# A change to a kernel

A Trainium2 kernel in raw Bass. Each change is traced through the code before it is run; then its result is given, and at the end why.

## The inputs

The reference program's inputs, by name, type and shape:

~~~text
x: float32 [16, 256, 256]
ctx_1024: float32 [16, 256, 256]
L0_xattn_Wq: float32 [256, 256]
L0_xattn_bq: float32 [256]
L0_xattn_Wk: float32 [256, 256]
L0_xattn_bk: float32 [256]
L0_xattn_Wv: float32 [256, 256]
L0_xattn_bv: float32 [256]
L0_xattn_Wo: float32 [256, 256]
L0_xattn_bo: float32 [256]
L0_ffn_w_gate: float32 [704, 256]
L0_ffn_w_up: float32 [704, 256]
L0_ffn_w_down: float32 [256, 704]
L1_ffn_router_weight: float32 [256, 8]
L1_ffn_w1: float32 [8, 256, 704]
L1_ffn_w2: float32 [8, 352, 256]
~~~

## The kernel

This version passes the check below. Parts that the changes do not touch are left out, as marked.

~~~python
from contextlib import ExitStack
import numpy as np
import concourse.bass as bass
from concourse import mybir
F32 = mybir.dt.float32
BF16 = mybir.dt.bfloat16
I32 = mybir.dt.int32
ALU = mybir.AluOpType
ACT = mybir.ActivationFunctionType
X = mybir.AxisListType.X
P = 128
B, S, D = 16, 256, 256
CH = D // P
TT = S // P
NT = B * TT
FF = 704
HALF = FF // 2
FCH = -(-FF // P)
# ... lines 19 to 71 left out
def allocators(nc, ctx):
    def sb(name, shape, dt=F32):
        return ctx.enter_context(nc.sbuf_tensor(name, shape, dt))
    def psum(name, shape, dt=F32):
        return ctx.enter_context(nc.psum_tensor(name, shape, dt))
    def sem(name):
        return ctx.enter_context(nc.semaphore(name))
    return sb, psum, sem
def stage_weights(nc, k, w):
    with ExitStack() as ctx:
        sb, psum, sem = allocators(nc, ctx)
# ... lines 83 to 88 left out
        ps = psum("ps_w", [P, 8, 512])
        loaded, ids, pe_done, evac, wide_ready = (sem(n) for n in ("w_loaded", "ids", "w_pe", "w_evac", "w_wide"))
        NLOAD = 4 + 3 * CH + 1
        with nc.Block() as block:
            @block.sync
            def _(sp):
# ... lines 95 to 100 left out
                full = (FCH - 1) * P
                for j, m in enumerate(("gate", "up")):
                    sp.dma_start(k.gu[:, j, 0:FCH - 1], w[m][0:full].rearrange("(c p) i -> p c i", p=P)).then_inc(k.ffn_loaded, 16)
                    sp.dma_start(k.gu[0:FF - full, j, FCH - 1], w[m][full:FF]).then_inc(k.ffn_loaded, 16)
                sp.dma_start(k.dn[:], w["down"].rearrange("(c p) f -> p c f", p=P)).then_inc(k.ffn_loaded, 16)
# ... lines 106 to 125 left out
            def _(dve):
                nc.vector.memset(k.gu[FF - (FCH - 1) * P:, :, FCH - 1], 0.0)
# ... lines 128 to 180 left out
def stage_correlate(nc, k, x, ctx_in, ctx_heads, lag_rows, ctx_vo, k_parts):
    with ExitStack() as ctx:
        sb, psum, sem = allocators(nc, ctx)
# ... lines 184 to 199 left out
        ps_x = psum("a_ps_x", [P, CH, S])
        ps_c = psum("a_ps_c", [P, CH, S])
        ps_g = psum("a_ps_g", [P, CH, S])
        ps_y = psum("a_ps_y", [P, 512])
        ps_v = psum("a_ps_v", [P, TT, D])
# ... lines 205 to 390 left out
def stage_lags(nc, k, lag_rows, mix_rows):
    with ExitStack() as ctx:
        sb, psum, sem = allocators(nc, ctx)
# ... lines 394 to 409 left out
        ps_m = psum("l_ps_m", [B, 512])
        ps_a = psum("l_ps_a", [1, 512])
        ps_b = psum("l_ps_b", [B, 512])
        loaded, lag_ready, pe_done, mean_ready, sel_ready, z_ready, e_ready, w_ready, stored, stretched, settled = (
            sem("l_" + n) for n in ("loaded", "lag", "pe", "mean", "sel", "z", "e", "w", "stored", "stretched", "settled"))
        work = [fp4_work(sb, f"l4{p}", FCH * D // BLK) for p in range(2)]
        matrices = [(k.gu[:, j].rearrange("p c (g k) -> p (c g) k", k=BLK), FCH * D // BLK) for j in range(2)]
# ... lines 417 to 449 left out
            @block.scalar
            def _(act):
                act.wait_ge(z_ready, 1)
                nc.scalar.activation(e[:], z[:], ACT.Exp, bias=peak[:], accum_out=total[:]).then_inc(e_ready, 1)
            @block.vector
            def _(dve):
                dve.wait_ge(k.ffn_loaded, 16 * 5)
                for j, (m, groups) in enumerate(matrices):
                    after(dve, settled, j - 1)
                    fp4_stretch(nc, dve, m, groups, work[j % 2]).then_inc(stretched, 1)
                dve.wait_ge(pe_done, 1)
                nc.vector.tensor_scalar(mean[:], ps_m[:, 0:S], 1.0 / D, None, ALU.mult).then_inc(mean_ready, 1)
                dve.wait_ge(pe_done, 2)
                nc.vector.tensor_scalar(allmean[:], ps_a[:, 0:S], 1.0 / B, None, ALU.mult)
                dve.drain()
                nc.vector.max(top[:], allmean[:])
                dve.drain()
                nc.vector.max_index(where[:], top[:], allmean[:])
                dve.drain()
                nc.vector.tensor_copy(wheref[:], where[:])
                dve.wait_ge(lag_ready, 1)
                dve.drain()
                for j in range(TOP_LAGS):
                    nc.vector.tensor_scalar(hit[:, j], lag[:], wheref[:, j:j + 1], None, ALU.is_equal)
                dve.drain()
                nc.vector.tensor_reduce(sel[:], hit[:].rearrange("p j s -> p s j"), X, ALU.add).then_inc(sel_ready, 1)
                dve.wait_ge(pe_done, 3)
                nc.vector.tensor_scalar(mask[:], ps_b[:, 0:S], -1.0, BIG, ALU.add, ALU.mult)
                nc.vector.tensor_tensor(z[:], mean[:], ps_b[:, 0:S], ALU.mult)
                dve.drain()
                nc.vector.tensor_tensor(z[:], z[:], mask[:], ALU.add)
                dve.drain()
                nc.vector.tensor_reduce(peak[:], z[:], X, ALU.max, negate=True).then_inc(z_ready, 1)
                dve.wait_ge(e_ready, 1)
                nc.vector.reciprocal(inv[:], total[:])
                dve.drain()
                nc.vector.tensor_scalar(twice[:, 0], e[:], inv[:], None, ALU.mult)
                nc.vector.tensor_scalar(twice[:, 1], e[:], inv[:], None, ALU.mult)
                dve.drain()
                nc.vector.memset(top[:], 0.0).then_inc(w_ready, 1)
def quant_head(nc, dve, src, groups, amax, scale, inv, val, unit):
    n = src.shape[0]
    nc.vector.tensor_reduce(amax, src, X, ALU.max, apply_absolute_value=True)
    dve.drain()
    nc.vector.tensor_scalar(scale, amax, 1.0 / 6.0, 1e-12, ALU.mult, ALU.max)
    dve.drain()
    nc.vector.reciprocal(inv, scale)
    dve.drain()
    nc.vector.scalar_tensor_tensor(out=val, in0=src, scalar=TIES_DOWN, in1=inv.unsqueeze(2).to_broadcast([n, groups, BLK]),
                                   op0=ALU.mult, op1=ALU.mult)
    dve.drain()
    nc.vector.tensor_scalar(unit.bitcast(I32), val.bitcast(I32), EXPONENT, None, ALU.bitwise_and)
    dve.drain()
    return nc.vector.tensor_scalar(unit, unit, 1.0, ROUND_HALF, ALU.max, ALU.mult)
def stage_mix_ffn(nc, k, x, ctx_vo, mix_rows):
    with ExitStack() as ctx:
        sb, psum, sem = allocators(nc, ctx)
        GX, GH = TT * D // BLK, FF // BLK
        xt = sb("b_x", [P, 2, TT, D])
        vo = sb("b_vo", [P, 2, TT, D])
        mix = sb("b_mix", [P, 2, TT, S])
        stats = sb("b_stats", [P, TT, 6])
        moments = sb("b_moments", [P, TT, 2])
        spread = sb("b_spread", [P, TT])
        rstd = sb("b_rstd", [P, 2, TT])
        shift = sb("b_shift", [P, 2, TT])
        xn = sb("b_xn", [P, 2, TT, D])
        x_amax, x_scale, x_inv = (sb("b_" + n, [P, GX]) for n in ("amax", "scale", "inv"))
        x_val, x_unit, x_tmp = (sb("b_" + n, [P, GX, BLK]) for n in ("val", "unit", "tmp"))
        xq = sb("b_xq", [P, TT, D])
        qT = sb("b_qT", [P, 2, TT, CH, P])
        sg = sb("f_sg", [P, 2, 2, HALF])
        h = sb("f_h", [P, FF])
        h_amax, h_inv = (sb("f_" + n, [P, GH]) for n in ("amax", "inv"))
        h_scale = sb("f_scale", [P, 2, GH])
        h_val, h_unit = (sb("f_" + n, [P, 2, GH, BLK]) for n in ("val", "unit"))
        h_tmp = sb("f_tmp", [P, GH, BLK])
        hq = sb("f_hq", [P, 2, FF])
        hqT = sb("f_hqT", [P, FCH, P])
        o_stats = sb("f_stats", [P, 6])
# ... lines 530 to 536 stand in the diff
        ps_w = ps_h[:].rearrange("p (a b) n -> p a (b n)", a=2)
        ld = [sem("b_ld0"), sem("b_ld1")]
        (mix_done, x1_ready, var_ready, rstd_ready, shift_ready, xn_ready, x_stretched, xq_ready, xt_done, qT_ready) = (
            sem("b_" + n) for n in ("mix_done", "x1", "var", "rstd", "shift", "xn", "stretched", "xq", "xt_done", "qT"))
        (gate_done, h_done, silu_done, h_free, stretched, hq_ready, t_done, t_out, d_done, x2_ready) = (
            sem("f_" + n) for n in ("gate", "h_done", "silu", "h_free", "stretched", "hq", "t_done", "t_out",
                                    "d_done", "x2"))
        w_turned, w_out = sem("b_w_turned"), sem("b_w_out")
        CHUNKS = 3 * CH
        groups = lambda a: a.rearrange("p t (g k) -> p (t g) k", k=BLK)
        hgroups = lambda a: a.rearrange("p (g k) -> p g k", k=BLK)
        bank = lambda f: ps_t[:, f // 4, f % 4]
        xr = lambda n: k.xr[:, bass.ds(n * TT, TT)]
        row = lambda m: k.xr[:, bass.ds(m, 1)].rearrange("p t d -> p (t d)")
        def has(index, limit):
            return not isinstance(index, int) or 0 <= index < limit
        def steps(eng, step):
            for n in range(-3, 1):
                step(n, n // 2, n % 2)
            with eng.Fori(0, (B - 4) // 2) as i:
                step(i * 2 + 1, i, 1)
                step(i * 2 + 2, i + 1, 0)
            for n in range(B - 3, B):
                step(n, n // 2, n % 2)
        with nc.Block() as block:
            @block.sync
            def _(sp):
                def load(n, p):
                    after(sp, x1_ready, n - 1)
                    sp.dma_start(xt[:, p], x[bass.ds(n, 1)].rearrange("b (t p) d -> p (b t) d", p=P)).then_inc(ld[p], 16)
                    sp.dma_start(vo[:, p], ctx_vo[bass.ds(n, 1)].rearrange("b (t p) d -> p (b t) d", p=P)).then_inc(ld[p], 16)
                    sp.dma_start(mix[:, p], bass.AP(tensor=mix_rows.tensor, offset=n * (2 * S) + 1,
                                                    ap=[[1, P], [P, TT], [1, S]])).then_inc(ld[p], 16)
                for n in range(2):
                    load(n, n)
                with sp.Fori(0, B // 2 - 1) as i:
                    for p in range(2):
                        load(i * 2 + 2 + p, p)
            @block.gpsimd
            def _(pool):
                def rstd_of(n, p):
                    pool.wait_ge(var_ready, n + 1)
                    after(pool, xn_ready, n - 1)
                    pool.sem_inc(k.taken, 1)
                    nc.gpsimd.tensor_scalar(spread[:], moments[:, :, 1], EPS, None, ALU.add)
                    pool.drain()
                    nc.gpsimd.tensor_tensor(rstd[:, p], spread[:], k.neghalf[:, 0:TT], ALU.pow).then_inc(rstd_ready, 1)
                def settle_x(n):
                    pool.wait_ge(x_stretched, n + 1)
                    after(pool, xt_done, n)
                    nc.gpsimd.tensor_tensor(x_val[:], x_tmp[:], x_unit[:], ALU.subtract)
                    pool.drain()
                    nc.gpsimd.tensor_tensor(groups(xq[:]), x_val[:], x_scale[:].unsqueeze(2).to_broadcast([P, GX, BLK]),
                                            ALU.mult).then_inc(xq_ready, 1)
                def settle(m, q):
                    pool.wait_ge(stretched, m + 1)
                    after(pool, t_done, m - 1)
                    nc.gpsimd.tensor_tensor(h_tmp[:], h_val[:, q], h_unit[:, q], ALU.add)
                    pool.drain()
                    nc.gpsimd.tensor_tensor(h_val[:, q], h_tmp[:], h_unit[:, q], ALU.subtract)
                    pool.drain()
                    nc.gpsimd.tensor_tensor(hgroups(hq[:, q]), h_val[:, q],
                                            h_scale[:, q].unsqueeze(2).to_broadcast([P, GH, BLK]), ALU.mult).then_inc(hq_ready, 1)
                def step(n, i, p):
                    if has(n + 2, B):
                        settle_x(n + 2)
                    if has(2 * n + 2, NT):
                        settle(2 * n + 2, 0)
                    if has(n + 3, B):
                        rstd_of(n + 3, 1 - p)
                    if has(2 * n + 3, NT):
                        settle(2 * n + 3, 1)
                steps(pool, step)
            @block.scalar
            def _(act):
                def weights():
                    for r in range(CHUNKS):
                        act.wait_ge(w_turned, r + 1)
                        which, c = divmod(r, CH)
                        if which < 2:
                            nc.scalar.activation(k.guT[:, c, which * FF:(which + 1) * FF], ps_w[:, r % 2, 0:FF], ACT.Copy).then_inc(w_out, 1)
                        else:
                            src = ps_w[:, r % 2, 0:FCH * P].rearrange("p (f h) -> p f h", f=FCH)
                            nc.scalar.activation(k.dnT[:, 0:FCH - 1, c * P:(c + 1) * P], src[:, 0:FCH - 1], ACT.Copy)
                            nc.scalar.activation(k.dnT[0:P // 2, FCH - 1, c * P:(c + 1) * P], src[0:P // 2, FCH - 1],
                                                 ACT.Copy).then_inc(w_out, 1)
                def normed(n, p):
                    act.wait_ge(shift_ready, n + 1)
                    after(act, x_stretched, n - 1)
                    for t in range(TT):
                        m = nc.scalar.activation(xn[:, p, t], row(n * TT + t), ACT.Identity, bias=shift[:, p, t:t + 1],
                                                 scale=rstd[:, p, t:t + 1])
                    m.then_inc(xn_ready, 1)
                def turned(n, p):
                    act.wait_ge(xt_done, n + 1)
                    after(act, h_done, 2 * n - 2)
                    nc.scalar.activation(qT[:, p], ps_x, ACT.Copy).then_inc(qT_ready, 1)
                def hidden_turned(m):
                    act.wait_ge(t_done, m + 1)
                    after(act, d_done, m)
                    nc.scalar.activation(hqT[:, 0:FCH - 1], ps_t[:].rearrange("p a b k -> p (a b) k")[:, 0:FCH - 1], ACT.Copy)
                    nc.scalar.activation(hqT[0:P // 2, FCH - 1], bank(FCH - 1)[0:P // 2], ACT.Copy).then_inc(t_out, 1)
                def silu(m, q):
                    act.wait_ge(gate_done, m + 1)
                    after(act, h_free, m - 1)
                    nc.scalar.activation(sg[:, q], ps_h[:, 0:2, 0:HALF], ACT.Silu).then_inc(silu_done, 1)
                def step(n, i, p):
                    if has(2 * n, NT):
                        hidden_turned(2 * n)
                    if has(2 * n + 3, NT):
                        silu(2 * n + 3, 1)
                    if has(n + 2, B):
                        turned(n + 2, p)
                    if has(2 * n + 1, NT):
                        hidden_turned(2 * n + 1)
                    if has(2 * n + 4, NT):
                        silu(2 * n + 4, 0)
                    if has(n + 3, B):
                        normed(n + 3, 1 - p)
                weights()
                steps(act, step)
            @block.vector
            def _(dve):
                def add(n, i, p):
                    dve.wait_ge(ld[p % 2], (i + p // 2) * 48 + 48)
                    dve.wait_ge(mix_done, n + 1)
                    nc.vector.tensor_tensor(xr(n), ps_o, xt[:, p % 2], ALU.add).then_inc(x1_ready, 1)
                    dve.drain()
                    for t in range(TT):
                        nc.vector.bn_stats(stats[:, t:t + 1].rearrange("p t s -> p (t s)"), row(n * TT + t))
                    dve.drain()
                    for t in range(TT):
                        m = nc.vector.bn_aggr(moments[:, t], stats[:, t])
                    m.then_inc(var_ready, 1)
                def shift_of(n, p):
                    dve.wait_ge(rstd_ready, n + 1)
                    nc.vector.scalar_tensor_tensor(out=shift[:, p], in0=moments[:, :, 0], scalar=-1.0, in1=rstd[:, p],
                                                   op0=ALU.mult, op1=ALU.mult).then_inc(shift_ready, 1)
                def quant_x(n, p):
                    dve.wait_ge(xn_ready, n + 1)
                    after(dve, xq_ready, n)
                    quant_head(nc, dve, groups(xn[:, p]), GX, x_amax[:], x_scale[:], x_inv[:], x_val[:], x_unit[:])
                    dve.drain()
                    nc.vector.tensor_tensor(x_tmp[:], x_val[:], x_unit[:], ALU.add).then_inc(x_stretched, 1)
                def hidden(m, q):
                    dve.wait_ge(silu_done, m + 1)
                    dve.wait_ge(h_done, m + 1)
                    nc.vector.tensor_tensor(h[:].rearrange("p (a n) -> p a n", a=2), sg[:, q], ps_h[:, 2:4, 0:HALF],
                                            ALU.mult).then_inc(h_free, 1)
                def quant_h(m, q):
                    dve.drain()
# ... lines 688 to 696 stand in the diff
                    nc.vector.bn_aggr(o_moments[:], o_stats[:])
                    dve.drain()
                    nc.vector.tensor_copy(k.mv[:, bass.ds(m, 1)].rearrange("p t s -> p (t s)"), o_moments[:])
                def step(n, i, p):
# ... lines 701 to 707 stand in the diff
                        add(n + 3, i + 1, p + 1)
                    if has(2 * n + 3, NT):
                        quant_h(2 * n + 3, 1)
# ... lines 711 to 723 stand in the diff
                def mixed(n, i, p):
                    pe.wait_ge(ld[p % 2], (i + p // 2) * 48 + 48)
                    after(pe, qT_ready, n - 1)
                    after(pe, x1_ready, n)
                    for t in range(TT):
                        for r in range(TT):
                            m = nc.tensor.matmul(ps_o[:, t], mix[:, p % 2, r, t * P:(t + 1) * P], vo[:, p % 2, TT - 1 - r],
                                                 start=(r == 0), stop=(r == TT - 1))
                    m.then_inc(mix_done, 1)
                def weights():
                    for r in range(CHUNKS):
                        which, c = divmod(r, CH)
                        after(pe, w_out, r - 1)
                        flat = ps_w[:, r % 2]
                        for f in range(FCH):
                            n = min(P, FF - f * P)
                            if which < 2:
                                m = nc.tensor.transpose(flat[:, f * P:f * P + n], k.gu[0:n, which, f, c * P:(c + 1) * P],
                                                        k.ident[0:n, 0:n])
                            else:
                                m = nc.tensor.transpose(flat[0:n, f * P:(f + 1) * P], k.dn[:, c, f * P:f * P + n], k.ident[:])
                        m.then_inc(w_turned, 1)
                    pe.wait_ge(w_out, CHUNKS)
                def x_turn(n):
                    pe.wait_ge(xq_ready, n + 1)
                    pe.wait_ge(x1_ready, min(n + 2, B) if isinstance(n, int) else n + 2)
                    for t in range(TT):
                        for c in range(CH):
                            m = nc.tensor.transpose(ps_x[:, t, c], xq[:, t, c * P:(c + 1) * P], k.ident[:])
                    m.then_inc(xt_done, 1)
                def h_turn(m, q):
                    pe.wait_ge(hq_ready, m + 1)
                    after(pe, t_out, m)
                    for f in range(FCH):
                        w_ = min(P, FF - f * P)
                        t = nc.tensor.transpose(bank(f)[0:w_], hq[:, q, f * P:f * P + w_], k.ident[:])
                    t.then_inc(t_done, 1)
                def hidden(m, n, p, t):
                    pe.wait_ge(qT_ready, n + 1)
                    after(pe, silu_done, m)
                    for q in range(4):
                        if q == 2:
                            after(pe, h_free, m)
                        for c in range(CH):
                            a = nc.tensor.matmul(ps_h[:, q, 0:HALF], qT[:, p, t, c], k.guT[:, c, q * HALF:(q + 1) * HALF],
                                                 start=(c == 0), stop=(c == CH - 1))
# ... lines 770 to 781 stand in the diff
                        h_turn(2 * n, 0)
                    if has(2 * n + 3, NT):
                        hidden(2 * n + 3, n + 1, 1 - p, 1)
                    if has(n + 3, B):
                        mixed(n + 3, i + 1, p + 1)
# ... lines 787 to 793 stand in the diff
                        h_turn(2 * n + 1, 1)
# ... lines 795 to 801 stand in the diff
        eng.wait_ge(sem, value)
def token_std(nc, k, var, std, done):
    nc.scalar.activation(std[:], var, ACT.Sqrt, bias=k.eps[:, 0:1]).then_inc(done, 1)
def token_rstd(nc, k, dve, std, done):
    dve.wait_ge(done, 1)
    nc.vector.reciprocal(k.rstd[:], std[:])
    dve.drain()
def stage_window_attention(nc, k, ctx_in, k_parts, q_parts, m_rows, w1, w2):
    NP = 6
    Q_RUNS = ((0, 0, 3, 1), (3 * HD, 0, 2, 1), (5 * HD, 0, 1, 1))
    K_RUNS = ((0, 0, 1, 3), (3 * HD, 1, 1, 2), (5 * HD, 2, 1, 1))
    RUNS = len(Q_RUNS) + len(K_RUNS)
    KS = NP * HD
    KM = KS + 3
    G = HEADS // 2
    HH = HEADS // 2
    LEAD = 3
    with ExitStack() as ctx:
        sb, psum, sem = allocators(nc, ctx)
        spread = sb("c_spread", [P, NT])
        cv = sb("c_cv", [P, TT, D])
        qn = sb("c_qn", [P, TT, D])
        qres = sb("c_qres", [P, CH, S])
        qp = sb("c_qp", [P, CH, 3, S], BF16)
        qst = sb("c_qst", [P, 2, HEADS, S], BF16)
        kst = sb("c_kst", [P, 2, HEADS, S], BF16)
        va = sb("c_va", [P, 2, TT, HEADS, 32])
        negmax = sb("c_negmax", [P, HEADS, TT])
        mres = sb("c_mres", [P, TT, HH])
        ms = sb("c_ms", [P, 2, TT, 3, HH], BF16)
        mT = sb("c_mT", [3 * HH, 2, S], BF16)
        probs = sb("c_probs", [P, 2, 2, TT, S])
        oT = sb("c_oT", [P, 4, S])
        den = sb("c_den", [P, TT, HEADS])
        att = sb("c_att", [P, TT, D])
        stats = sb("c_stats", [P, TT, 6])
        moments = sb("c_moments", [P, TT, 2])
        ps_s = psum("c_ps_s", [P, 2, 512])
        ps_t = psum("c_ps_t", [P, 2, 512])
        ps_o = psum("c_ps_o", [P, 4, S])
        ps_m = psum("c_ps_m", [P, 2, 512])
        q_view = ps_m[:, 0].rearrange("p (c t) -> p c t", c=CH)
        m_view = ps_m[:, 1].bitcast(BF16)[0:3 * HH, 0:S]
        (ld_cv, rstd_ready, q_normed, q_turned, q_hi, q_rest, q_mid, q_split, q_stored, s_done, max_done,
         st_done, exp_done, pv_done, ot_out, to_done, o_read, x3_ready, va_ready, m_split, tm_done, tm_out, mw, consts) = (
            sem("c_" + n) for n in (
                "ld_cv", "rstd", "q_normed", "q_turned", "q_hi", "q_rest", "q_mid", "q_split", "q_stored", "s_done", "max_done",
                "st_done", "exp_done", "pv_done", "ot_out", "to_done", "o_read", "x3",
                "va", "m_split", "tm_done", "tm_out", "mw", "consts"))
        stk = [[sem(f"c_stk{h}{p}") for p in range(2)] for h in range(2)]
        m_in = [sem("c_m_in0"), sem("c_m_in1")]
        taken = k.taken
        seen = k.seen
        tok = lambda a, n: a[bass.ds(n, 1)].rearrange("b (t p) d -> p (b t) d", p=P)
        by_head = lambda a: a.rearrange("p t (c d h) -> p (t c) h d", c=CH, d=HD)
        def has(n):
            return not isinstance(n, int) or n < B
        def steps(eng, step):
            step(0, 0, 0)
            with eng.Fori(0, (B - LEAD - 1) // 2) as i:
                step(i * 2 + 1, i, 1)
                step(i * 2 + 2, i + 1, 0)
            for n in range(B - LEAD, B):
                step(n, n // 2, n % 2)
        def sp_store_q(sp, n):
            after(sp, q_stored, n * 16)
            sp.sem_inc(seen, 1)
            sp.wait_ge(q_split, n + 1)
            sp.sem_inc(seen, 1)
            sp.dma_start(q_parts[bass.ds(n, 1)].rearrange("b c s e t -> e (b c s) t"),
                         qp[:].rearrange("e c s t -> e (c s) t")).then_inc(q_stored, 16)
        def sp_stack_k(sp, n, p, half):
            for row, part, count, copies in K_RUNS:
                parts = k_parts[part:part + 1, bass.ds(n * HD, HD), half * HH * S:(half + 1) * HH * S]
                if copies > 1:
                    parts = parts.to_broadcast([copies, HD, HH * S])
                sp.dma_start(kst[row:row + HD * copies, p, half * HH:(half + 1) * HH], parts).then_inc(stk[half][p], 16)
        def sp_stack_q(sp, n, p, half):
            if half == 0:
                sp.wait_ge(q_stored, n * 16 + 16)
                sp.sem_inc(seen, 1)
            for row, part, count, copies in Q_RUNS:
                parts = q_parts[bass.ds(n, 1), half, part:part + count]
                sp.dma_start(qst[row:row + HD * count, p, half * HH:(half + 1) * HH],
# ... lines 886 to 1181 left out
def stage_router(nc, k, x3n, router):
    with ExitStack() as ctx:
        sb, psum, sem = allocators(nc, ctx)
# ... lines 1185 to 1189 left out
        ps_t = psum("r_ps_t", [P, 2, TT, CH, P])
        ps_l = psum("r_ps_l", [P, 2, 512])
# ... lines 1192 to 1271 left out
def stage_route(nc, k):
    with ExitStack() as ctx:
        sb, psum, sem = allocators(nc, ctx)
# ... lines 1275 to 1285 left out
        ps = psum("t_ps", [P, 2, 512])
# ... lines 1287 to 1368 left out
def stage_invert(nc, k):
    U = 8
    with ExitStack() as ctx:
        sb, psum, sem = allocators(nc, ctx)
# ... lines 1373 to 1377 left out
        ps = psum("d_ps", [P, 512])
        ready, added = sem("d_ready"), sem("d_added")
        with nc.Block() as block:
            @block.vector
            def _(dve):
# ... lines 1383 to 1402 left out
                nc.vector.tensor_copy(k.row[:], result[:, 1])
# ... lines 1404 to 1416 left out
def stage_experts(nc, k, x3n, ys):
    with ExitStack() as ctx:
        sb, psum, sem = allocators(nc, ctx)
        xb = sb("e_x", [P, 2, D])
        idx = sb("e_idx", [P, 2], I32)
        row = sb("e_row", [P, 2], I32)
# ... lines 1423 to 1427 left out
        ps_h = psum("e_ps_h", [P, 2, 2, 512])
        ps_x = psum("e_ps_x", [P, CH, P])
        ps_g = psum("e_ps_g", [P, ECH, P])
        ps_y = psum("e_ps_y", [P, 512])
# ... lines 1432 to 1445 left out
        with nc.Block() as block:
            @block.gpsimd
            def _(pool):
# ... lines 1449 to 1452 left out
                def scatter(i, p, n):
                    pool.wait_ge(y_out, n + 1)
                    pool.sem_inc(k.taken, 1)
                    pool.indirect_dma_start(ys, bass.IndirectOffsetOnAxis(ap=row[:, p:p + 1], axis=0), yt[:, p], None).then_inc(stored[p], 16)
# ... lines 1457 to 1497 left out
            def _(dve):
                def y_evac(n, i, p):
                    dve.wait_ge(y_done, n + 1)
                    after(dve, stored[p], i * 16)
                    nc.vector.tensor_copy(row[:, p:p + 1], k.row[:, bass.ds(n, 1)])
# ... lines 1503 to 1526 left out
            def _(pe):
# ... lines 1528 to 1550 left out
                def down(n, off):
                    pe.wait_ge(tg_out, n + 1)
                    after(pe, y_out, n)
                    for c in range(ECH):
                        r = min(P, EF - c * P)
                        m = nc.tensor.matmul(ps_y[:, 0:D], gT[0:r, c], w2[0:r, bass.ds(off + c * D, D)],
                                             start=(c == 0), stop=(c == ECH - 1))
                    m.then_inc(y_done, 1)
# ... lines 1559 to 1564 left out
                def step(n, i, p):
# ... lines 1566 to 1574 left out
                    down(n - 1, off2)
# ... lines 1576 to 1578 left out
                down(JOBS - 1, off2)
def stage_combine(nc, k, ys, out):
    R = 4
    with ExitStack() as ctx:
        sb, psum, sem = allocators(nc, ctx)
# ... lines 1584 to 1627 left out
def xattn_ffn(nc, x, ctx_in, ctx_heads, Wq, bq, Wk, bk, Wv, bv, Wo, bo, w_gate, w_up, w_down, router, w1, w2, out):
# ... lines 1629 to 1633 left out
    with ExitStack() as ctx:
        sb, psum, sem = allocators(nc, ctx)
# ... lines 1636 to 1658 left out
        with ExitStack() as layer0:
# ... lines 1660 to 1667 left out
            k.gu = sb0("gu", [P, 2, FCH, D])
# ... lines 1669 to 1671 left out
            k.dnT = sb0("dnT", [P, FCH, D])
            stage_weights(nc, k, {"Wq": Wq, "Wk": Wk, "Wv": Wv, "Wo": Wo, "bq": bq, "bk": bk, "bv": bv, "bo": bo,
                                  "gate": w_gate, "up": w_up, "down": w_down})
# ... lines 1675 to 1692 left out
        k.row = sb("row", [P, JOBS], I32)
# ... lines 1694 to 1722 left out
~~~

## The check

Each version is built for the chip and then run in the instruction-level simulator with its race detector on. The run must end, and the outputs must be finite and agree with the reference within bounds. A version can fail by a data race, a semaphore race, a deadlock, NaN or inf, wrong values, a read of memory that it has not written, or a refusal by the build. The simulator fills memory that was never written with NaN and refuses most reads of bytes that still belong to an earlier tile.

## Change 1, to the kernel above

~~~diff
--- before.py
+++ after.py
@@ -530,7 +530,7 @@
         o_moments = sb("f_moments", [P, 2])
         ps_h = psum("f_ps_h", [P, 4, 512])
         ps_t = psum("f_ps_t", [P, 2, 4, P])
-        ps_d = psum("f_ps_d", [P, 512])
+        ps_d = psum("f_ps_d", [P, 2, D])
         ps_m = psum("b_ps_m", [P, 512])
         ps_o = ps_m[:].rearrange("p (t d) -> p t d", t=TT)
         ps_x = ps_m[:].rearrange("p (t c k) -> p t c k", t=TT, c=CH)
@@ -688,9 +688,9 @@
                     after(dve, hq_ready, m - 1)
                     quant_head(nc, dve, hgroups(h[:]), GH, h_amax[:], h_scale[:, q], h_inv[:], h_val[:, q],
                                h_unit[:, q]).then_inc(stretched, 1)
-                def finish(m):
+                def finish(m, q):
                     dve.wait_ge(d_done, m + 1)
-                    nc.vector.tensor_tensor(row(m), ps_d[:, 0:D], row(m), ALU.add).then_inc(x2_ready, 1)
+                    nc.vector.tensor_tensor(row(m), ps_d[:, q], row(m), ALU.add).then_inc(x2_ready, 1)
                     dve.drain()
                     nc.vector.bn_stats(o_stats[:], row(m))
                     dve.drain()
@@ -701,7 +701,7 @@
                     if has(2 * n + 2, NT):
                         quant_h(2 * n + 2, 0)
                     if has(2 * n - 1, NT):
-                        finish(2 * n - 1)
+                        finish(2 * n - 1, 1)
                     if has(2 * n + 3, NT):
                         hidden(2 * n + 3, 1)
                     if has(n + 3, B):
@@ -711,13 +711,13 @@
                     if has(n + 3, B):
                         shift_of(n + 3, 1 - p)
                     if has(2 * n, NT):
-                        finish(2 * n)
+                        finish(2 * n, 0)
                     if has(2 * n + 4, NT):
                         hidden(2 * n + 4, 0)
                     if has(n + 3, B):
                         quant_x(n + 3, 1 - p)
                 steps(dve, step)
-                finish(NT - 1)
+                finish(NT - 1, 1)
                 dve.drain()
             @block.tensor
             def _(pe):
@@ -770,12 +770,12 @@
                         if q == 1:
                             a.then_inc(gate_done, 1)
                     a.then_inc(h_done, 1)
-                def down(m):
+                def down(m, q):
                     pe.wait_ge(t_out, m + 1)
-                    after(pe, x2_ready, m)
+                    after(pe, x2_ready, m - 1)
                     for f in range(FCH):
                         w_ = min(P, FF - f * P)
-                        a = nc.tensor.matmul(ps_d[:, 0:D], hqT[0:w_, f], k.dnT[0:w_, f], start=(f == 0), stop=(f == FCH - 1))
+                        a = nc.tensor.matmul(ps_d[:, q], hqT[0:w_, f], k.dnT[0:w_, f], start=(f == 0), stop=(f == FCH - 1))
                     a.then_inc(d_done, 1)
                 def step(n, i, p):
                     if has(2 * n, NT):
@@ -787,7 +787,7 @@
                     if isinstance(n, int) and n == -3:
                         weights()
                     if has(2 * n, NT):
-                        down(2 * n)
+                        down(2 * n, 0)
                     if has(n + 2, B):
                         x_turn(n + 2)
                     if has(2 * n + 1, NT):
@@ -795,7 +795,7 @@
                     if has(2 * n + 4, NT):
                         hidden(2 * n + 4, n + 2, p, 0)
                     if has(2 * n + 1, NT):
-                        down(2 * n + 1)
+                        down(2 * n + 1, 1)
                 steps(pe, step)
 def after(eng, sem, value):
     if not isinstance(value, int) or value > 0:
~~~

### Trace

1. The diff, hunk by hunk:
 - `ps_d` changes from `[P, 512]` to `[P, 2, D]` (PSUM).
 - `finish(m)` becomes `finish(m, q)` and reads `ps_d[:, q]` in place of `ps_d[:, 0:D]`.
 - The vector `step` calls `finish(2 * n - 1, 1)` and `finish(2 * n, 0)`; the tail calls `finish(NT - 1, 1)`.
 - `down(m)` becomes `down(m, q)`, its wait falls from `after(pe, x2_ready, m)` to `after(pe, x2_ready, m - 1)`, and the matmul writes `ps_d[:, q]`.
 - The tensor `step` calls `down(2 * n, 0)` and `down(2 * n + 1, 1)`.

2. Size and banks. `[P, 2, 256]` fp32 is 2 * 256 * 4 = 2048 bytes per partition, the same as `[P, 512]`. The stage holds `ps_h` 4 banks, `ps_t` 2, `ps_d` 1 and `ps_m` 1, which is 8 in all, so space is unchanged. Since the other tensors are whole banks, `ps_d` is one bank: slot 0 is bytes 0-1023 and slot 1 is bytes 1024-2047 of the same bank, on all 128 partitions.

3. Slot pairing. Does `finish` read the slot that `down` wrote? `down(2 * n, 0)` puts even m in slot 0, and `finish(2 * n, 0)` reads it. `down(2 * n + 1, 1)` puts odd m in slot 1, and `finish(2 * n - 1, 1)` reads it. The tail is m = NT - 1 = 31, odd, slot 1. All agree, and each slot is written before `d_done` reaches m + 1, which `dve.wait_ge(d_done, m + 1)` awaits.

4. Reuse of the same bytes. `down(m)` overwrites the slot of m - 2. `finish(m-2)` brings `x2_ready` to m - 1, and the new wait asks for m - 1. For m = 0 and 1 the value is -1 and 0, so no wait, and neither slot has been used. For m = 2, the first loop trip, the wait is 1, met by `finish(0)`. For m = 31 it is 30, met by `finish(29)`. Byte reuse is covered.

5. Accumulation bits. `down(m)` begins with `start=(f == 0)`, which clears the bits of the whole bank, the other slot included. The group in the other slot is already issued in full on the tensor queue (six matmuls, FCH = 6), and matmuls complete in program order. The Trainium skill's PSUM page says only bits are cleared, not data, so the finished sum in the other slot survives. No wrong sum arises here.

6. Bank sharing between engines. With the new wait, `down(m)` may write slot m % 2 while `finish(m-1)` reads slot (m-1) % 2. Can these overlap? The same PSUM page states that a TensorE write and a VectorE read in one bank × quadrant collide even at disjoint columns, and that the hardware does not arbitrate. So another order between `finish(m-1)` and `down(m)` must exist for safety.

7. Test with m = 1. On the vector queue, step 0 runs `quant_h(2, 0)`, (no `finish(-1)`), `hidden(3, 1)`, `add(3, ...)`, `quant_h(3, 1)`, `shift_of(3, ...)`, `finish(0, 0)`. On the tensor queue, step 0 runs `h_turn(0)`, `hidden(3)`, `mixed(3)`, `down(0, 0)`, `x_turn(2)`, `h_turn(1)`, `hidden(4)`, `down(1, 1)`. The waits before `down(1, 1)`:
 - `x_turn(2)`: `xq_ready` 3 and `x1_ready` 4. The latter comes from `add(3)`, which lies before `finish(0)`.
 - `h_turn(1)`: `hq_ready` 2, from `settle(1)`, which needs `stretched` 2, from `quant_h(1)` in vector step -1.
 - `hidden(4)`: `silu_done` 4 from `silu(3)`, and `h_free` 4 from vector `hidden(3)`, before `finish(0)`. Its `qT_ready` 3 comes from `turned(2)`.
 - `down(1)`: `t_out` 2, from `hidden_turned(1)`, which needs `t_done` 2 and `d_done` 1.
None is issued by the vector engine after `finish(0)`. In the other direction, `finish(0)` waits `d_done` 1 only, which `down(0)` satisfies. The two are unordered.

8. Could the scalar or gpsimd queue carry an order in? ACT step 0 runs `hidden_turned(0)`, `silu(3)`, `turned(2)`, `hidden_turned(1)`. `silu(3)` waits `gate_done` 4 and `h_free` 2; `turned(2)` waits `xt_done` 3 and `h_done` 2. Neither involves `x2_ready` or a vector result after `finish(0)`. Pool contributes `settle_x(2)` and `settle(1)`, fed by `quant_x(2)` and `quant_h(1)`, both from step -1. No hidden order.

9. A middle trip, m = 2n with n = 5: `down(10, 0)` waits `x2_ready` 9, that is `finish(8)`. `finish(9, 1)` stands in vector step 5 after `quant_h(12, 0)`. Before `down(10)`, the tensor queue's needs include `h_free` 13 (vector `hidden(12)`, step 4), `x1_ready` 8 (`add(7)`, step 4), `hq_ready` 11 (`quant_h(10)`, step 4) and `qT_ready` 7 (`turned(6)`, itself fed by `quant_x(6)` in step 3); `silu_done` 13 and `t_out` 11 come from ACT's `silu(12)` and `hidden_turned(10)`, which wait for no later vector result. All lie before vector step 5. So `finish(9)` reading slot 1 and `down(10)` writing slot 0 are unordered too. The removed `x2_ready >= m` was the only line keeping them apart.

10. Last trip: `down(31, 1)` waits `x2_ready` 30, `finish(29)`; `finish(30, 0)` may be reading. At n = 15 `x_turn` and `hidden` are absent; `h_turn(31, 1)` still stands before `down(31, 1)`, but its `hq_ready` 32 is fed by `quant_h(31, 1)` in vector step 14, before `finish(30, 0)`.

11. Remaining places. The matmul output of 256 fp32 lies within one bank, and `tensor_tensor` still has one PSUM input, `ps_d[:, q]`, with `row(m)` in SBUF; both are legal. `hqT` is still guarded by `after(act, d_done, m)`, whose increments are unchanged. `x2_ready` is raised only by the vector queue and `d_done` only by the tensor queue, so each wait names a monotone count from one engine. The looser wait can only be met earlier, so no deadlock is added. `x2_ready` has no other use inside the printed stage.

12. Weighing. Bytes, slots and counts agree, so values as such are not the first fault. The certain defect is that the two slots share one bank while the wait that separated write from read has been relaxed by one: `down(m)` against `finish(m-1)` is unordered for every m from 1 to 31. Whether the engines touch in the same cycle depends on the schedule, but 31 unordered pairs leave many chances, and an order-based detector sees the first pair. The residual doubt is only whether the detector treats disjoint columns of one bank as a conflict. The forecast is a PSUM bank conflict reported as a data race.

Verdict before the run: it fails with a data race (chance of passing: 8 in 100).

### Result

The version failed with a data race.

~~~text
PsumBankConflict: PSUM bank conflict (core 0): DVE READ(f_ps_d) and the earlier PE WRITE(f_ps_d) both use PSUM bank 6, partitions 0-31, and nothing orders them: the earlier instruction is PE instruction #492 and engine DVE is only synchronized with PE instructions through #469.
Prior Instruction I-2041 :  PE Matmult out=[dt.float32@f_ps_d_set+256:[[512, 128], [1, 256]]] in=[dt.float32@dnT_set+1024:[[1536, 128], [1, 256]], dt.float32@f_hqT_set+512:[[768, 128], [1, 128]]] start_tensor_calc=False stop_tensor_calc=False tile_size=(128, 128) tile_position=(0, 0) 
Current Instruction I-1455 : DVE TensorTensor wait:S[f_d_done]>=1 out=[dt.float32@x_set:[[8192, 128], [1, 256]]] in=[dt.float32@f_ps_d_set:[[512, 128], [1, 256]], dt.float32@x_set:[[8192, 128], [1, 256]]] op=AluOpType.add  update:S[f_x2]++1
~~~

## Why change 1 failed

Another version passed the same check. Against the failing version (the hunks that bear on the fault; 4 others are left out):

~~~diff
--- before.py
+++ after.py
@@ -530,7 +530,7 @@
         o_moments = sb("f_moments", [P, 2])
         ps_h = psum("f_ps_h", [P, 4, 512])
         ps_t = psum("f_ps_t", [P, 2, 4, P])
-        ps_d = psum("f_ps_d", [P, 2, D])
+        ps_d = psum("f_ps_d", [P, 512])
         ps_m = psum("b_ps_m", [P, 512])
         ps_o = ps_m[:].rearrange("p (t d) -> p t d", t=TT)
         ps_x = ps_m[:].rearrange("p (t c k) -> p t c k", t=TT, c=CH)
@@ -688,9 +688,10 @@
                     after(dve, hq_ready, m - 1)
                     quant_head(nc, dve, hgroups(h[:]), GH, h_amax[:], h_scale[:, q], h_inv[:], h_val[:, q],
                                h_unit[:, q]).then_inc(stretched, 1)
-                def finish(m, q):
+                def residual(m):
                     dve.wait_ge(d_done, m + 1)
-                    nc.vector.tensor_tensor(row(m), ps_d[:, q], row(m), ALU.add).then_inc(x2_ready, 1)
+                    nc.vector.tensor_tensor(row(m), ps_d[:, 0:D], row(m), ALU.add).then_inc(x2_ready, 1)
+                def moments_of(m):
                     dve.drain()
                     nc.vector.bn_stats(o_stats[:], row(m))
                     dve.drain()
@@ -770,12 +776,12 @@
                         if q == 1:
                             a.then_inc(gate_done, 1)
                     a.then_inc(h_done, 1)
-                def down(m, q):
+                def down(m):
                     pe.wait_ge(t_out, m + 1)
-                    after(pe, x2_ready, m - 1)
+                    after(pe, x2_ready, m)
                     for f in range(FCH):
                         w_ = min(P, FF - f * P)
-                        a = nc.tensor.matmul(ps_d[:, q], hqT[0:w_, f], k.dnT[0:w_, f], start=(f == 0), stop=(f == FCH - 1))
+                        a = nc.tensor.matmul(ps_d[:, 0:D], hqT[0:w_, f], k.dnT[0:w_, f], start=(f == 0), stop=(f == FCH - 1))
                     a.then_inc(d_done, 1)
                 def step(n, i, p):
                     if has(2 * n, NT):
~~~

The message names the DVE add of `finish(0, 0)` (wait `f_d_done` >= 1, reading `f_ps_d_set` at offset 0) and a PE matmul writing `f_ps_d_set+256`. That is slot 1. Its operands sit at `hqT` 512 = 4 * 128 and `dnT` 1024 = 4 * 256, so it is the f = 4 matmul of `down(1, 1)`.

`ps_d` as `[P, 2, D]` is 2048 bytes, one bank, so both slots share it. `after(pe, x2_ready, m - 1)` gives no wait at m = 1, and nothing the tensor queue awaits before `down(1, 1)` comes from the vector queue after `finish(0, 0)`. The add knows PE only through #469. The four transposes of `x_turn(2)`, six of `h_turn(1)`, eight matmuls of `hidden(4)` and five of `down(1, 1)` make 23, and 469 + 23 = 492, so #469 is likely the last matmul of `down(0, 0)`.

The rule comes from the message and the PSUM page: two engines on one bank and quadrant need an order, whatever the columns. The restored `after(pe, x2_ready, m)` supplies that order and cures the fault; it also protected the passing kernel. Splitting `finish` into `residual` and `moments_of` is not the cure. A chip is harmed if the accesses overlap: the page measures an error and wrong read data, disjoint columns included.

The trace in hindsight. Step 7 decided it: its pair, `finish(0)` against `down(1, 1)`, is the pair in the message, and step 6 gave the bank rule behind it. The recount agrees: six matmuls per `down`, one bank of 2048 bytes, and waits of 1 at m = 2, 9 at m = 10 and 30 at m = 31. The result settles the doubt left in step 12: disjoint columns of one bank do count as a conflict for the checker. The pairs of steps 9 and 10 were not run, since the message stops at the first. No step rested on left-out lines.

To carry over. When a one-bank PSUM buffer is split into two halves for double buffering and the reuse wait is loosened by one, check whether the halves share a bank and quadrant; if they do, the PE write of one half and the DVE read of the other still need an order between them.
